# Pacing of the deferred layer-norm steps between attention and FFN work in the fused attention and FFN kernel

A Trainium2 kernel in Tile, reviewed for correctness before it was run.

## The reference

~~~python
import numpy as np
import jax
import jax.numpy as jnp
def _softmax(x, axis=-1):
    return jax.nn.softmax(x, axis=axis)
def _gelu(x):
    return jax.nn.gelu(x, approximate=True)
def _silu(x):
    return jax.nn.silu(x)
def _sigmoid(x):
    return jax.nn.sigmoid(x)
def _layernorm(x, axis=-1, eps=1e-05):
    m = jnp.mean(x, axis=axis, keepdims=True)
    v = jnp.var(x, axis=axis, keepdims=True)
    return (x - m) / jnp.sqrt(v + eps)
def _scatter_add(tgt, idx, src, axis=0):
    return tgt.at[idx].add(src)
def _segment_sum(src, seg, n):
    return jax.ops.segment_sum(src, seg, n)
kernel_name = 'mk_seq_postln_d1_jaxref_r4_7253f3'
def setup_inputs(seed: int=0):
    np.random.seed(seed)
    _w = jnp.asarray
    def _L0_attn_setup():
        import jax, jax.numpy as jnp
        import numpy as np
        B, N, C, H = (4, 2048, 256, 16)
        D = C // H
        EPS = 1e-05
        key = jax.random.key(seed)
        ks = jax.random.split(key, 10)
        s = 1.0 / np.sqrt(C)
        return {'x': jax.random.normal(ks[0], (B, N, C), jnp.float32), 'Wq': jax.random.uniform(ks[1], (C, C), jnp.float32, -s, s), 'bq': jax.random.uniform(ks[2], (C,), jnp.float32, -s, s), 'Wk': jax.random.uniform(ks[3], (C, C), jnp.float32, -s, s), 'bk': jax.random.uniform(ks[4], (C,), jnp.float32, -s, s), 'Wv': jax.random.uniform(ks[5], (C, C), jnp.float32, -s, s), 'bv': jax.random.uniform(ks[6], (C,), jnp.float32, -s, s), 'Wo': jax.random.uniform(ks[7], (C, C), jnp.float32, -s, s), 'bo': jax.random.uniform(ks[8], (C,), jnp.float32, -s, s), 'ln_g': jnp.ones((C,), jnp.float32), 'ln_b': jnp.zeros((C,), jnp.float32)}
    _L0_attn_in = _L0_attn_setup()
    def _L0_ffn_setup():
        import jax, jax.numpy as jnp
        import numpy as np
        LN_EPS = 1e-05
        def layer_norm(x, g, b):
            mu = jnp.mean(x, axis=-1, keepdims=True)
            var = jnp.mean(jnp.square(x - mu), axis=-1, keepdims=True)
            return (x - mu) * jax.lax.rsqrt(var + LN_EPS) * g + b
        def ternary_quant(w):
            scale = 1.0 / jnp.clip(jnp.mean(jnp.abs(w)), 1e-05)
            wq = jnp.clip(jnp.round(w * scale), -1.0, 1.0) / scale
            return w + jax.lax.stop_gradient(wq - w)
        key = jax.random.key(seed)
        ks = jax.random.split(key, 3)
        dim, hidden = (256, 1024)
        B, S = (8, 256)
        x = jax.random.normal(ks[0], (B, S, dim), dtype=jnp.float32)
        w1 = jax.random.normal(ks[1], (hidden, dim), dtype=jnp.float32) * 0.02
        w2 = jax.random.normal(ks[2], (dim, hidden), dtype=jnp.float32) * 0.02
        return {'x': x, 'ln1_g': jnp.ones((dim,), jnp.float32), 'ln1_b': jnp.zeros((dim,), jnp.float32), 'w1': w1, 'b1': jnp.zeros((hidden,), jnp.float32), 'ln2_g': jnp.ones((hidden,), jnp.float32), 'ln2_b': jnp.zeros((hidden,), jnp.float32), 'w2': w2, 'b2': jnp.zeros((dim,), jnp.float32)}
    _L0_ffn_in = _L0_ffn_setup()
    _d = {'L0_attn_x': _L0_attn_in['x'], 'L0_attn_Wq': _L0_attn_in['Wq'], 'L0_attn_bq': _L0_attn_in['bq'], 'L0_attn_Wk': _L0_attn_in['Wk'], 'L0_attn_bk': _L0_attn_in['bk'], 'L0_attn_Wv': _L0_attn_in['Wv'], 'L0_attn_bv': _L0_attn_in['bv'], 'L0_attn_Wo': _L0_attn_in['Wo'], 'L0_attn_bo': _L0_attn_in['bo'], 'L0_attn_ln_g': _L0_attn_in['ln_g'], 'L0_attn_ln_b': _L0_attn_in['ln_b'], 'L0_ffn_ln1_g': _L0_ffn_in['ln1_g'], 'L0_ffn_ln1_b': _L0_ffn_in['ln1_b'], 'L0_ffn_w1': _L0_ffn_in['w1'], 'L0_ffn_b1': _L0_ffn_in['b1'], 'L0_ffn_ln2_g': _L0_ffn_in['ln2_g'], 'L0_ffn_ln2_b': _L0_ffn_in['ln2_b'], 'L0_ffn_w2': _L0_ffn_in['w2'], 'L0_ffn_b2': _L0_ffn_in['b2']}
    _x0 = _d['L0_attn_x']
    _d['L0_attn_x'] = jax.random.normal(jax.random.fold_in(jax.random.key(seed), 1), (8, 1024, 256), dtype=_x0.dtype)
    del _x0
    return _d
def reference(L0_attn_x, L0_attn_Wq, L0_attn_bq, L0_attn_Wk, L0_attn_bk, L0_attn_Wv, L0_attn_bv, L0_attn_Wo, L0_attn_bo, L0_attn_ln_g, L0_attn_ln_b, L0_ffn_ln1_g, L0_ffn_ln1_b, L0_ffn_w1, L0_ffn_b1, L0_ffn_ln2_g, L0_ffn_ln2_b, L0_ffn_w2, L0_ffn_b2):
    def _L0_attn_ref(x, Wq, bq, Wk, bk, Wv, bv, Wo, bo, ln_g, ln_b):
        import jax, jax.numpy as jnp
        import numpy as np
        B, N, C, H = (4, 2048, 256, 16)
        D = C // H
        EPS = 1e-05
        b, n, c = x.shape
        q = x @ Wq.T + bq
        k = x @ Wk.T + bk
        v = x @ Wv.T + bv
        split = lambda z: z.reshape(b, n, H, D).transpose(0, 2, 1, 3)
        q, k, v = (split(q), split(k), split(v))
        q = jax.nn.softmax(q, axis=-1)
        k = jax.nn.softmax(k, axis=-2)
        state = jnp.einsum('bhnd,bhne->bhde', k, v)
        out = jnp.einsum('bhnd,bhde->bhne', q, state)
        out = out.transpose(0, 2, 1, 3).reshape(b, n, c)
        mu = out.mean(-1, keepdims=True)
        var = out.var(-1, keepdims=True)
        out = (out - mu) * jax.lax.rsqrt(var + EPS) * ln_g + ln_b
        return out @ Wo.T + bo
    def _L0_ffn_ref(x, ln1_g, ln1_b, w1, b1, ln2_g, ln2_b, w2, b2):
        import jax, jax.numpy as jnp
        import numpy as np
        LN_EPS = 1e-05
        def layer_norm(x, g, b):
            mu = jnp.mean(x, axis=-1, keepdims=True)
            var = jnp.mean(jnp.square(x - mu), axis=-1, keepdims=True)
            return (x - mu) * jax.lax.rsqrt(var + LN_EPS) * g + b
        def ternary_quant(w):
            scale = 1.0 / jnp.clip(jnp.mean(jnp.abs(w)), 1e-05)
            wq = jnp.clip(jnp.round(w * scale), -1.0, 1.0) / scale
            return w + jax.lax.stop_gradient(wq - w)
        h = layer_norm(x, ln1_g, ln1_b)
        h = jnp.einsum('bsd,hd->bsh', h, ternary_quant(w1)) + b1
        h = jax.nn.gelu(h, approximate=False)
        h = layer_norm(h, ln2_g, ln2_b)
        out = jnp.einsum('bsh,dh->bsd', h, ternary_quant(w2)) + b2
        return out
    x = L0_attn_x
    x = _layernorm(x + _L0_attn_ref(x, L0_attn_Wq, L0_attn_bq, L0_attn_Wk, L0_attn_bk, L0_attn_Wv, L0_attn_bv, L0_attn_Wo, L0_attn_bo, L0_attn_ln_g, L0_attn_ln_b), axis=-1)
    x = _layernorm(x + _L0_ffn_ref(x, L0_ffn_ln1_g, L0_ffn_ln1_b, L0_ffn_w1, L0_ffn_b1, L0_ffn_ln2_g, L0_ffn_ln2_b, L0_ffn_w2, L0_ffn_b2), axis=-1)
    return x
_drawn_inputs = setup_inputs
def setup_inputs(seed=0):
    import zlib
    import numpy as np
    out = dict(_drawn_inputs(seed))
    spreads = {'L0_attn_ln_g': (1.0, 0.2),
     'L0_attn_ln_b': (0.0, 0.1),
     'L0_ffn_ln1_g': (1.0, 0.2),
     'L0_ffn_ln1_b': (0.0, 0.1),
     'L0_ffn_b1': (0.0, 0.1),
     'L0_ffn_ln2_g': (1.0, 0.2),
     'L0_ffn_ln2_b': (0.0, 0.1),
     'L0_ffn_b2': (0.0, 0.1)}
    factors = {'L0_attn_bq': 8.0, 'L0_attn_bk': 8.0}
    for name, (base, spread) in spreads.items():
        noise = np.random.default_rng([zlib.crc32(name.encode()), seed]).standard_normal(out[name].shape)
        drawn = base * np.exp(spread * noise) if base else spread * noise
        out[name] = jnp.asarray(drawn.astype(out[name].dtype))
    for name, factor in factors.items():
        out[name] = (out[name] * factor).astype(out[name].dtype)
    return out
~~~

## The kernel before

This version passed the check below.

~~~python
from contextlib import ExitStack
import concourse.bass as bass
import concourse.tile as tile
from concourse import mybir
from concourse.masks import make_identity
from concourse._compat import with_exitstack
F32 = mybir.dt.float32
I32 = mybir.dt.int32
F32R = mybir.dt.float32r
AF = mybir.ActivationFunctionType
ALU = mybir.AluOpType
AX = mybir.AxisListType
P = 128
EPS = 1e-5
ROUND = 12582912.0
RSQRT_SEED = float(0x5F3759DF)
@with_exitstack
def attn_ffn_postln_kernel(
    ctx: ExitStack,
    tc: tile.TileContext,
    x: bass.AP,
    wqkv: bass.AP,
    wo: bass.AP,
    w1: bass.AP,
    w2: bass.AP,
    rows: bass.AP,
    cols: bass.AP,
    out: bass.AP,
):
    nc = tc.nc
    B, N, C = x.shape
    HID = w1.shape[1]
    D = 16
    H = C // D
    KC = C // P
    HC = HID // P
    NT = N // P
    G = 4
    NB = NT // G
    TB = G * P
    const = ctx.enter_context(tc.tile_pool(name="const", bufs=1))
    xpool = ctx.enter_context(tc.tile_pool(name="xpool", bufs=1))
    small = ctx.enter_context(tc.tile_pool(name="small", bufs=4))
    big = ctx.enter_context(tc.tile_pool(name="big", bufs=1))
    ps = ctx.enter_context(tc.tile_pool(name="ps", bufs=2, space=bass.MemoryType.PSUM))
    wqkv_sb = const.tile([P, KC, 3 * C], F32, name="wqkv_sb")
    wo_sb = const.tile([P, KC, C], F32, name="wo_sb")
    t1 = const.tile([P, KC, HID], F32R, name="t1")
    t2 = const.tile([P, HC, C], F32R, name="t2")
    rows_sb = const.tile([P, 3, C], F32, name="rows_sb")
    cols_sb = const.tile([P, cols.shape[1]], F32, name="cols_sb")
    xs = [xpool.tile([P, NT, C], F32, tag=f"x{b}", name=f"x{b}") for b in range(B)]
    x0 = x[0].rearrange("(p t) c -> p t c", p=P)
    w3 = wqkv.rearrange("(k p) o -> p k o", p=P)
    bkv = const.tile([P, 2 * KC], F32, name="bkv")
    nc.sync.dma_start(xs[0][:, 0:G, :], x0[:, 0:G, :])
    nc.scalar.dma_start(wqkv_sb[:, :, C : 2 * C], w3[:, :, C : 2 * C])
    with nc.allow_non_contiguous_dma("two vectors of 256"):
        nc.gpsimd.dma_start(bkv, rows[C : 3 * C].rearrange("(i p) -> p i", p=P))
    nc.scalar.dma_start(wqkv_sb[:, :, 0:C], w3[:, :, 0:C])
    nc.gpsimd.dma_start(rows_sb[:, 0, :], rows[0:C].partition_broadcast(P))
    nc.sync.dma_start(xs[0][:, G:NT, :], x0[:, G:NT, :])
    nc.scalar.dma_start(cols_sb, cols)
    nc.scalar.dma_start(wo_sb, wo.rearrange("(k p) o -> p k o", p=P))
    nc.scalar.dma_start(wqkv_sb[:, :, 2 * C :], w3[:, :, 2 * C :])
    nc.gpsimd.dma_start(
        rows_sb[:, 1:3, :].rearrange("p a c -> p (a c)"),
        rows[3 * C : 5 * C].partition_broadcast(P),
    )
    for b in range(1, B):
        nc.sync.dma_start(xs[b], x[b].rearrange("(p t) c -> p t c", p=P))
    bq_b, bo_b, b2_b = rows_sb[:, 0, :], rows_sb[:, 1, :], rows_sb[:, 2, :]
    ln_g, ln_b = cols_sb[:, 0:2], cols_sb[:, 2:4]
    ln1_g, ln1_b = cols_sb[:, 4:6], cols_sb[:, 6:8]
    ln2_g, ln2_b = cols_sb[:, 8:16], cols_sb[:, 16:24]
    ident = const.tile([P, P], F32, name="ident")
    make_identity(nc, ident)
    ones = const.tile([P, P], F32, name="ones")
    nc.vector.memset(ones, 1.0)
    mask = const.tile([P, P], F32, name="mask")
    nc.gpsimd.memset(mask, 1.0)
    mask3 = mask.rearrange("p (h d) -> p h d", d=D)
    nc.gpsimd.affine_select(
        out=mask3, in_=mask3, compare_op=ALU.is_ge, fill=0.0, base=0,
        pattern=[[-D, P // D], [0, D]], channel_multiplier=1,
    )
    nc.gpsimd.affine_select(
        out=mask3, in_=mask3, compare_op=ALU.is_ge, fill=0.0, base=D - 1,
        pattern=[[D, P // D], [0, D]], channel_multiplier=-1,
    )
    def finish_all(steps):
        while True:
            try:
                next(steps)
            except StopIteration as end:
                return end.value
    def rsqrt(v, name):
        n = v.shape[1]
        y = small.tile([P, 2 * NT], F32, tag="ny", name=f"ny_{name}")[:, :n]
        t = small.tile([P, 2 * NT], F32, tag="nt", name=f"nt_{name}")[:, :n]
        yi = y.bitcast(I32)
        nc.vector.tensor_scalar(yi, v.bitcast(I32), 1, None, ALU.logical_shift_right)
        yield
        nc.vector.tensor_scalar(yi, yi, -1.0, RSQRT_SEED, ALU.mult, ALU.add)
        for step in range(3):
            yield
            nc.vector.tensor_tensor(t, y, y, ALU.mult)
            yield
            nc.vector.scalar_tensor_tensor(t, t, -0.5, v, ALU.mult, ALU.mult)
            yield
            nc.vector.scalar_tensor_tensor(y, t, 1.5, y, ALU.add, ALU.mult)
        return y
    gs1 = const.tile([P, KC], F32, name="gs1")
    inv2 = const.tile([P, 1], F32, name="inv2")
    brow = const.tile([P, HID], F32R, name="brow")
    ones_r = const.tile([P, P], F32R, name="ones_r")
    g2sum = const.tile([P, C], F32, name="g2sum")
    bout = const.tile([P, C], F32, name="bout")
    nc.vector.memset(ones_r.bitcast(F32), 1.0)
    def quantise(w, t_sb, inv, name):
        t_all = t_sb.rearrange("p a b -> p (a b)")
        n = t_all.shape[1]
        o = min(w.shape[1], 512)
        def pieces(what):
            for k in range(w.shape[0] // P):
                for c in range(0, w.shape[1], o):
                    piece = big.tile([P, TB], F32, tag="hA", bufs=4, name=f"{what}_{name}_{k}_{c}")
                    nc.sync.dma_start(piece[:, :o], w[k * P : (k + 1) * P, c : c + o])
                    yield k * w.shape[1] + c, piece[:, :o]
        def ahead(it):
            last = next(it)
            for piece in it:
                yield last
                last = piece
            yield last
        part = small.tile([P, 8], F32, tag="part", name=f"part_{name}")
        for i, piece in ahead(pieces("wm")):
            yield
            nc.vector.tensor_reduce(
                part[:, i // o : i // o + 1], piece, AX.X, ALU.add, apply_absolute_value=True
            )
        yield
        one = small.tile([P, 1], F32, tag="one", name=f"one_{name}")
        nc.vector.tensor_reduce(one, part[:, : n // o], AX.X, ALU.add)
        yield
        total = ps.tile([P, TB], F32, tag="tp", bufs=2, name=f"total_{name}")
        nc.tensor.matmul(total[:, 0:1], ones, one, start=True, stop=True)
        mean = small.tile([P, 1], F32, tag="mean", name=f"mean_{name}")
        nc.vector.tensor_scalar(mean, total[:, 0:1], 1.0 / (P * n), 1e-5, ALU.mult, ALU.max)
        scale = small.tile([P, 1], F32, tag="scale", name=f"scale_{name}")
        nc.vector.reciprocal(scale, mean)
        nc.vector.reciprocal(inv, scale)
        for i, piece in ahead(pieces("wq")):
            yield
            nc.vector.tensor_scalar(piece, piece, scale, 1.0, ALU.mult, ALU.min)
            nc.vector.tensor_scalar(piece, piece, -1.0, ROUND, ALU.max, ALU.add)
            nc.vector.tensor_scalar(t_all[:, i : i + o], piece, ROUND, None, ALU.subtract)
    def spread(made, cols, vec, name):
        if not made:
            made.append(big.tile([P, HC, P], F32, tag="h0", bufs=2, name=f"col_{name}"))
        for j in cols:
            nc.vector.tensor_scalar(made[0][:, j, :], ones, vec[:, j : j + 1], None, ALU.mult)
        return made[0]
    def prepare1():
        inv1 = const.tile([P, 1], F32, name="inv1")
        yield from quantise(w1, t1, inv1, "w1")
        nc.vector.tensor_scalar(gs1, ln1_g, inv1, None, ALU.mult)
        sel = const.tile([P, 1], F32, name="sel")
        nc.vector.tensor_tensor(sel, ident[:, 0:1], ident[:, 1:2], ALU.subtract)
        for j in range(0, HID, 512):
            yield
            b1_b = big.tile([P, TB], F32, tag="hA", bufs=4, name=f"b1_{j}")
            nc.sync.dma_start(
                b1_b, rows[5 * C + j : 5 * C + j + TB].partition_broadcast(P)
            )
            col = spread([], range(KC), ln1_b, f"1_{j}")
            yield
            pb = ps.tile([P, TB], F32, tag="tp", bufs=2, name=f"pb_{j}")
            for k in range(KC):
                nc.tensor.matmul(
                    pb, col[:, k, :], t1[:, k, j : j + 512].bitcast(F32),
                    start=(k == 0), stop=(k == KC - 1),
                )
            full = b1_b
            nc.vector.scalar_tensor_tensor(full, pb, inv1, b1_b, ALU.mult, ALU.add)
            yield
            hi = big.tile([P, TB], F32R, tag="hA", bufs=4, name=f"hi_{j}")
            nc.vector.tensor_copy(hi, full)
            nc.vector.tensor_scalar(full, full, ident[:, 1:2], None, ALU.mult)
            nc.vector.scalar_tensor_tensor(
                brow[:, j : j + 512], hi.bitcast(F32), sel, full, ALU.mult, ALU.add
            )
    def prepare2():
        yield from quantise(w2, t2, inv2, "w2")
        for i, vec in enumerate((ln2_g, ln2_b)):
            made = []
            for j in range(0, HC, 2):
                yield
                col = spread(made, (j, j + 1), vec, f"2_{i}")
            yield
            pg = ps.tile([P, TB], F32, tag="tp", bufs=2, name=f"ps2_{i}")
            for j in range(HC):
                nc.tensor.matmul(
                    pg[:, 0:C], col[:, j, :], t2[:, j, :].bitcast(F32),
                    start=(j == 0), stop=(j == HC - 1),
                )
            if i == 0:
                nc.vector.tensor_copy(g2sum, pg[:, 0:C])
            else:
                nc.vector.scalar_tensor_tensor(bout, pg[:, 0:C], inv2, b2_b, ALU.mult, ALU.add)
    rs2_all = const.tile([P, B * NT], F32, name="rs2_all")
    wo_c = const.tile([P, KC, C], F32, name="wo_c")
    crow = const.tile([P, C], F32, name="crow")
    def prepare0():
        yield
        col = spread([], range(KC), ln_b, "0")
        pc = ps.tile([P, TB], F32, tag="tp", bufs=2, name="ps_crow")
        for k in range(KC):
            nc.tensor.matmul(
                pc[:, 0:C], col[:, k, :], wo_sb[:, k, :], start=(k == 0), stop=(k == KC - 1)
            )
        nc.vector.tensor_tensor(crow, pc[:, 0:C], bo_b, ALU.add)
        yield
        pm = ps.tile([P, TB], F32, tag="tp", bufs=2, name="ps_mean")
        for k in range(KC):
            nc.vector.tensor_scalar(
                wo_c[:, k, :], wo_sb[:, k, :], ln_g[:, k : k + 1], None, ALU.mult
            )
            nc.tensor.matmul(
                pm[:, 0:C], ones, wo_c[:, k, :], start=(k == 0), stop=(k == KC - 1)
            )
        for k in range(KC):
            nc.vector.scalar_tensor_tensor(
                wo_c[:, k, :], pm[:, 0:C], -1.0 / C, wo_c[:, k, :], ALU.mult, ALU.add
            )
    order = ctx.enter_context(tc.manual_schedule())
    blocks = [(b, g) for b in range(B) for g in range(NB)]
    xT, q, qT, ekT, ek, pa = {}, {}, {}, {}, {}, {}
    mb, z, mx, a0, aT, sT, sm = {}, {}, {}, {}, {}, {}, {}
    ys, mvo = {}, {}
    def x_of(i):
        b, g = blocks[i]
        return xs[b][:, g * G : (g + 1) * G, :]
    def turned(dst, src, k, name):
        pt = ps.tile([P, TB], F32, tag="tp", bufs=2, name=name)
        for t in range(G):
            nc.tensor.transpose(pt[:, t * P : (t + 1) * P], src[:, t, k * P : (k + 1) * P], ident)
        nc.scalar.copy(dst, pt)
    def turn_x(i, k):
        if i >= len(blocks):
            return
        if k == 0:
            xT[i] = big.tile([P, KC, TB], F32, tag="xT", bufs=2, name=f"xT_{i}")
        turned(xT[i][:, k, :], x_of(i), k, f"ptx_{i}_{k}")
    def keys(i, c):
        b, g = blocks[i]
        if g == 0 and c == 0:
            mb[b] = small.tile([P, NB, KC], F32, tag="mb", name=f"mb_{b}")
            z[b] = small.tile([P, NB, KC], F32, tag="z", name=f"z_{b}")
        if c == 0:
            mx[i] = small.tile([P, KC], F32, tag="mx", name=f"mx_{i}")
            ekT[i] = []
        pk = ps.tile([P, TB], F32, tag="w", bufs=4, name=f"pk_{i}_{c}")
        for k in range(KC):
            nc.tensor.matmul(
                pk, wqkv_sb[:, k, C + c * P : C + (c + 1) * P], xT[i][:, k, :],
                start=(k == 0), stop=(k == KC - 1),
            )
        nc.vector.tensor_reduce(mx[i][:, c : c + 1], pk, AX.X, ALU.max)
        ekT[i].append(pk)
    def keys_exp(i):
        b, g = blocks[i]
        nb = small.tile([P, KC], F32, tag="nb", name=f"nb_{i}")
        nc.vector.tensor_tensor(mb[b][:, g, :], mx[i], bkv[:, 0:KC], ALU.add)
        more(1)
        nc.vector.tensor_tensor(nb, bkv[:, 0:KC], mb[b][:, g, :], ALU.subtract)
        dst = big.tile([P, KC, TB], F32, tag="ekT", name=f"ekT_{i}")
        for c in range(KC):
            nc.scalar.activation(
                dst[:, c, :], ekT[i][c], AF.Exp, bias=nb[:, c : c + 1],
                accum_out=z[b][:, g, c : c + 1],
            )
        ekT[i] = dst
    def turn_keys(i, t):
        if t == 0:
            ek[i] = big.tile([P, G, C], F32, tag="ek", name=f"ek_{i}")
        pt = ps.tile([P, TB], F32, tag="tp", bufs=2, name=f"pte_{i}_{t}")
        for n in range(2):
            for c in range(KC):
                nc.tensor.transpose(
                    pt[:, (n * KC + c) * P : (n * KC + c + 1) * P],
                    ekT[i][:, c, (t + n) * P : (t + n + 1) * P], ident,
                )
        nc.scalar.copy(ek[i][:, t : t + 2, :].rearrange("p t c -> p (t c)"), pt)
    def queries(i, t):
        if t == 0:
            q[i] = big.tile([P, G, C], F32, tag="q", bufs=2, name=f"q_{i}")
        pq = ps.tile([P, 2, C], F32, tag="w", bufs=4, name=f"pq_{i}_{t}")
        for n in range(2):
            for k in range(KC):
                nc.tensor.matmul(
                    pq[:, n, :], xT[i][:, k, (t + n) * P : (t + n + 1) * P],
                    wqkv_sb[:, k, 0:C], start=(k == 0), stop=(k == KC - 1),
                )
        nc.vector.tensor_tensor(
            q[i][:, t : t + 2, :], pq, bq_b.unsqueeze(1).to_broadcast([P, 2, C]), ALU.add
        )
    def heads(i):
        return q[i].rearrange("p t (h d) -> p (t h) d", d=D)
    def queries_max(i):
        qm = small.tile([P, G * H], F32, tag="qm", bufs=2, name=f"qm_{i}")
        nc.vector.tensor_reduce(qm, heads(i), AX.X, ALU.max)
        nc.gpsimd.tensor_tensor(
            heads(i), heads(i), qm.unsqueeze(2).to_broadcast([P, G * H, D]), ALU.subtract
        )
    def queries_exp(i):
        nc.scalar.activation(heads(i), heads(i), AF.Exp)
    def queries_sum(i):
        rq = small.tile([P, G * H], F32, tag="rq", bufs=2, name=f"rq_{i}")
        nc.vector.tensor_reduce(rq, heads(i), AX.X, ALU.add)
        more(1)
        nc.vector.reciprocal(rq, rq)
        nc.gpsimd.tensor_tensor(
            heads(i), heads(i), rq.unsqueeze(2).to_broadcast([P, G * H, D]), ALU.mult
        )
    def turn_queries(i, k):
        if not 0 <= i < len(blocks):
            return
        if k == 0:
            qT[i] = big.tile([P, KC, TB], F32, tag="qT", bufs=3, name=f"qT_{i}")
        turned(qT[i][:, k, :], q[i], k, f"ptq_{i}_{k}")
    def keys_x(i, c):
        if c == 0:
            pa[i] = ps.tile([P, KC, C], F32, tag="w", bufs=4, name=f"pa_{i}")
        for t in range(G):
            nc.tensor.matmul(
                pa[i][:, c, :], ek[i][:, t, c * P : (c + 1) * P], x_of(i)[:, t, :],
                start=(t == 0), stop=(t == G - 1),
            )
    def blocks_sum(b):
        m = small.tile([P, KC], F32, tag="m", name=f"m_{b}")
        nc.vector.tensor_tensor(m, mb[b][:, 0, :], mb[b][:, 1, :], ALU.max)
        e = small.tile([P, NB, KC], F32, tag="e", name=f"e_{b}")
        more(1)
        nc.vector.tensor_tensor(
            e, mb[b], m.unsqueeze(1).to_broadcast([P, NB, KC]), ALU.subtract
        )
        nc.scalar.activation(e, e, AF.Exp)
        return e, m
    def blocks_scale(b, e, m):
        nc.vector.tensor_tensor(z[b], z[b], e, ALU.mult)
        more(1)
        nc.vector.tensor_tensor(m, z[b][:, 0, :], z[b][:, 1, :], ALU.add)
        more(1)
        nc.vector.reciprocal(m, m)
        more(1)
        nc.vector.tensor_tensor(e, e, m.unsqueeze(1).to_broadcast([P, NB, KC]), ALU.mult)
        for c in range(KC):
            nc.scalar.activation(
                a0[b][:, c, :], a0[b][:, c, :], AF.Copy, scale=e[:, 0, c : c + 1]
            )
    def blocks_add(b, e):
        for c in range(KC):
            nc.vector.scalar_tensor_tensor(
                a0[b][:, c, :], pa[2 * b + 1][:, c, :], e[:, 1, c : c + 1], a0[b][:, c, :],
                ALU.mult, ALU.add,
            )
    def state_turn(b):
        pt = ps.tile([P, TB], F32, tag="tp", bufs=2, name=f"pta_{b}")
        for k in range(KC):
            for c in range(KC):
                nc.tensor.transpose(
                    pt[:, (k * KC + c) * P : (k * KC + c + 1) * P],
                    a0[b][:, c, k * P : (k + 1) * P], ident,
                )
        aT[b] = big.tile([P, KC, C], F32, tag="aT", name=f"aT_{b}")
        nc.scalar.copy(aT[b].rearrange("p k c -> p (k c)"), pt)
    def state_values(b):
        pst = ps.tile([P, TB], F32, tag="tp", bufs=2, name=f"pst_{b}")
        sT[b] = big.tile([P, KC, P], F32, tag="sT", name=f"sT_{b}")
        for c in range(KC):
            for k in range(KC):
                nc.tensor.matmul(
                    pst[:, c * P : (c + 1) * P],
                    wqkv_sb[:, k, 2 * C + c * P : 2 * C + (c + 1) * P],
                    aT[b][:, k, c * P : (c + 1) * P], start=(k == 0), stop=(k == KC - 1),
                )
        for c in range(KC):
            nc.vector.scalar_tensor_tensor(
                sT[b][:, c, :], pst[:, c * P : (c + 1) * P], bkv[:, KC + c : KC + c + 1],
                mask, ALU.add, ALU.mult,
            )
    def state_out(b, c):
        if c == 0:
            sm[b] = big.tile([P, KC, P + C], F32, tag="sm", name=f"sm_{b}")
        pm = ps.tile([P, TB], F32, tag="tp", bufs=2, name=f"psm_{b}_{c}")
        s0, m0 = (0, P) if c == 0 else (C, 0)
        nc.tensor.transpose(pm[:, s0 : s0 + P], sT[b][:, c, :], ident)
        nc.tensor.matmul(
            pm[:, m0 : m0 + C], sT[b][:, c, :], wo_c[:, c, :], start=True, stop=True
        )
        nc.scalar.copy(sm[b][:, c, :], pm[:, 0 : P + C])
    def attend(i, t):
        if not 0 <= i < len(blocks):
            return
        b, g = blocks[i]
        if g == 0 and t == 0:
            mvo[b] = small.tile([P, NT, 2], F32, tag="mvo", name=f"mvo_{b}")
        if t == 0:
            ys[i] = big.tile([P, G, C], F32, tag="y", bufs=5, name=f"y_{i}")
        po = ps.tile([P, TB], F32, tag="o", bufs=2, name=f"po_{i}_{t}")
        for c in range(KC):
            nc.tensor.matmul(
                po[:, c * P : c * P + P + C], qT[i][:, c, t * P : (t + 1) * P],
                sm[b][:, c, :], start=(c == 0), stop=(c == KC - 1), skip_group_check=True,
            )
        o = big.tile([P, KC, P], F32, tag="o", bufs=4, name=f"o_{i}_{t}")
        nc.scalar.copy(o, po.rearrange("p (i c) -> p i c", c=P)[:, 0:4:3, :])
        nc.scalar.copy(ys[i][:, t, :], po[:, P : P + C])
        st = small.tile([P, 6], F32, tag="sto", name=f"sto_{i}_{t}")
        def rest():
            nc.vector.bn_stats(st, o.rearrange("p i c -> p (i c)"))
            yield
            nc.vector.bn_aggr(mvo[b][:, g * G + t, :], st)
        soon.append(rest())
    def norm(b, tiles):
        xb, n = xs[b], len(tiles)
        lo, hi = tiles[0], tiles[-1] + 1
        v = small.tile([P, 2 * NT], F32, tag="nv", name=f"nvo_{b}_{lo}")[:, :n]
        nc.vector.tensor_scalar(v, mvo[b][:, lo:hi, 1], EPS, None, ALU.add)
        yield
        rs = yield from rsqrt(v, f"o_{b}_{lo}")
        yield
        mv = small.tile([P, NT, 2], F32, tag="mvy", name=f"mvy_{b}_{lo}")[:, :n, :]
        late = []
        for t in tiles:
            nc.vector.scalar_tensor_tensor(
                xb[:, t, :], ys[2 * b + t // G][:, t % G, :], rs[:, t - lo : t - lo + 1],
                xb[:, t, :], ALU.mult, ALU.add,
            )
            yield
            st = small.tile([P, 6], F32, tag="st", name=f"st_y_{b}_{t}")
            nc.vector.bn_stats(st, xb[:, t, :])
            yield
            nc.vector.bn_aggr(mv[:, t - lo, :], st)
            yield
        v = small.tile([P, 2 * NT], F32, tag="nv", name=f"nvy_{b}_{lo}")[:, : 2 * n]
        nc.vector.tensor_scalar(v[:, :n], mv[:, :, 1], EPS, None, ALU.add)
        yield
        nc.vector.tensor_scalar(v[:, n:], mv[:, :, 1], 1.0 + EPS, EPS * EPS, ALU.mult, ALU.add)
        yield
        rs = yield from rsqrt(v, f"y_{b}_{lo}")
        yield
        sh = small.tile([P, NT], F32, tag="shy", name=f"shy_{b}_{lo}")[:, :n]
        nc.vector.scalar_tensor_tensor(sh, mv[:, :, 0], -1.0, rs[:, :n], ALU.mult, ALU.mult)
        rs2 = rs2_all[:, b * NT + lo : b * NT + hi]
        yield
        nc.vector.tensor_tensor(rs2, rs[:, n:], rs[:, :n], ALU.mult)
        yield
        nc.vector.tensor_tensor(rs2, rs2, v[:, :n], ALU.mult)
        for t in tiles:
            yield
            nc.scalar.activation(
                xb[:, t, :], xb[:, t, :], AF.Identity,
                bias=sh[:, t - lo : t - lo + 1], scale=rs[:, t - lo : t - lo + 1],
            )
    SLOTS = len(blocks) * HC
    LEAD = HC + 3
    h0, hT, h, u, pf, mv, rs, sc, ms = {}, {}, {}, {}, {}, {}, {}, {}, {}
    def halves(hi, lo, src, gain):
        nc.scalar.activation(hi, src, AF.Copy, scale=gain)
        nc.vector.scalar_tensor_tensor(lo, src, gain, hi.bitcast(F32), ALU.mult, ALU.subtract)
    def enter(i):
        b, g = blocks[i]
        h0[i] = big.tile([P, G, C], F32, tag="h0", bufs=2, name=f"h0_{i}")
        rs2 = rs2_all[:, b * NT + g * G : b * NT + (g + 1) * G]
        nc.gpsimd.tensor_tensor(
            h0[i], x_of(i), rs2.unsqueeze(2).to_broadcast([P, G, C]), ALU.mult
        )
        nc.gpsimd.tensor_tensor(
            x_of(i), x_of(i), bout.unsqueeze(1).to_broadcast([P, G, C]), ALU.add
        )
    def turn_input(i, k):
        if k == 0:
            tag, bufs = ("xT", 2) if i % 2 == 0 else ("qT", 3)
            hT[i] = [
                big.tile([P, KC, TB], F32R, tag=tag, bufs=bufs, name=f"hT_{i}_{s}")
                for s in range(2)
            ]
        pt = ps.tile([P, TB], F32, tag="tp", bufs=2, name=f"pth_{i}_{k}")
        for t in range(G):
            nc.tensor.transpose(
                pt[:, t * P : (t + 1) * P], h0[i][:, t, k * P : (k + 1) * P], ident
            )
        halves(hT[i][0][:, k, :], hT[i][1][:, k, :], pt, gs1[:, k : k + 1])
    def hidden(m):
        i, t, half = m // HC, m % HC // 2, m % 2
        if half == 0:
            if t == 0:
                h[i] = []
                mv[i] = small.tile([P, 2 * G, 2], F32, tag="mvh", name=f"mvh_{i}")
                if i == 0:
                    nc.vector.memset(mv[i][:, :G, :], 1.0)
            tag, bufs = ("hA", 4) if i % 2 == 0 else ("y", 5)
            h[i].append(big.tile([P, HID], F32, tag=tag, bufs=bufs, name=f"h_{i}_{t}"))
            h[i, t] = small.tile([P, 2], F32, tag="total", name=f"total_{i}_{t}")
        cols_j = slice(half * 512, (half + 1) * 512)
        ph = ps.tile([P, TB], F32, tag="w", bufs=4, name=f"ph_{m}")
        for s in range(2):
            for k in range(KC):
                nc.tensor.matmul(
                    ph, hT[i][s][:, k, t * P : (t + 1) * P], t1[:, k, cols_j],
                    start=(s == 0 and k == 0), stop=False,
                )
        nc.tensor.matmul(ph, ones_r, brow[:, cols_j], start=False, stop=True)
        nc.scalar.activation(
            h[i][t][:, cols_j], ph, AF.Gelu, accum_out=h[i, t][:, half : half + 1]
        )
        if half == 1:
            nc.vector.tensor_scalar(
                mv[i][:, G + t, 0:1], h[i, t][:, 0:1], h[i, t][:, 1:2], -1.0 / HID,
                ALU.add, ALU.mult,
            )
    def squares(i, t):
        sq = big.tile([P, HID], F32, tag="sq", name=f"sq_{i}_{t}")
        nc.scalar.activation(
            sq, h[i][t], AF.Square, bias=mv[i][:, G + t, 0:1], accum_out=mv[i][:, G + t, 1:2]
        )
    def turn(s):
        i, j = s // HC, s % HC
        tag, bufs = (("q", 2), ("ekT", 1), ("q", 2), ("ek", 1))[s % 4]
        u[s] = big.tile([P, 2, TB], F32R, tag=tag, bufs=bufs, name=f"u_{s}")
        pt = ps.tile([P, TB], F32, tag="tp", bufs=2, name=f"pt2_{s}")
        for t in range(G):
            nc.tensor.transpose(
                pt[:, t * P : (t + 1) * P], h[i][t][:, j * P : (j + 1) * P], ident
            )
        halves(u[s][:, 0, :], u[s][:, 1, :], pt, ln2_g[:, j : j + 1])
    def product(s):
        i, j = s // HC, s % HC
        if j == 0:
            pf[i] = [
                ps.tile([P, 2, C], F32, tag="o", bufs=2, name=f"pf_{i}_{n}") for n in range(2)
            ]
        for t in range(G):
            for n in range(2):
                nc.tensor.matmul(
                    pf[i][t // 2][:, t % 2, :], u[s][:, n, t * P : (t + 1) * P], t2[:, j, :],
                    start=(j == 0 and t % 2 == 0 and n == 0),
                    stop=(j == HC - 1 and n == 1), skip_group_check=True,
                )
    def finish(i, mean, rs):
        b, g = blocks[i]
        sh = small.tile([P, G], F32, tag="sh", name=f"sh_{i}")
        nc.vector.scalar_tensor_tensor(sh, mean, -1.0, rs, ALU.mult, ALU.mult)
        for t in range(G):
            x_t = x_of(i)[:, t, :]
            nc.gpsimd.tensor_scalar(
                x_t, x_t, rs[:, t : t + 1], sh[:, t : t + 1], ALU.mult, ALU.add
            )
        nc.sync.dma_start(
            out[b].rearrange("(p t) c -> p t c", p=P)[:, g * G : (g + 1) * G, :], x_of(i)
        )
    def add_mean(i, t):
        x_t = x_of(i)[:, t, :]
        nc.vector.scalar_tensor_tensor(x_t, g2sum, ms[i][:, t : t + 1], x_t, ALU.mult, ALU.add)
    def result_stats(i, t):
        if i == len(blocks) - 1 and t == 0:
            mv[i + 1] = small.tile([P, 2 * G, 2], F32, tag="mvh", name=f"mvh_{i + 1}")
        st = small.tile([P, 6], F32, tag="st", name=f"st_f3_{i}_{t}")
        nc.vector.bn_stats(st, x_of(i)[:, t, :])
        nc.vector.bn_aggr(mv[i + 1][:, t, :], st)
    def norms(s):
        i, j = s // HC, s % HC
        if j in (0, 1) and i > 0:
            result_stats(i - 1, 2 * j)
            result_stats(i - 1, 2 * j + 1)
        if i == len(blocks):
            return
        if j == 2:
            v = small.tile([P, 2 * G], F32, tag="nv", name=f"nv_f_{i}")
            nc.vector.tensor_scalar(v[:, :G], mv[i][:, :G, 1], EPS, None, ALU.add)
            nc.vector.tensor_scalar(v[:, G:], mv[i][:, G:, 1], 1.0 / HID, EPS, ALU.mult, ALU.add)
            rs[i] = finish_all(rsqrt(v, f"f_{i}"))
        if j == 3:
            if i > 0:
                finish(i - 1, mv[i][:, :G, 0], rs[i][:, :G])
            sc[i] = small.tile([P, G], F32, tag="sc", name=f"sc_{i}")
            nc.vector.tensor_scalar(sc[i], rs[i][:, G:], inv2, None, ALU.mult)
            ms[i] = small.tile([P, G], F32, tag="ms", name=f"ms_{i}")
            nc.vector.tensor_tensor(ms[i], sc[i], mv[i][:, G:, 0], ALU.mult)
        if j in (4, 5):
            add_mean(i, 2 * j - 8)
            add_mean(i, 2 * j - 7)
    def outputs(i):
        for t in range(G):
            x_t = x_of(i)[:, t, :]
            nc.vector.scalar_tensor_tensor(
                x_t, pf[i][t // 2][:, t % 2, :], sc[i][:, t : t + 1], x_t, ALU.mult, ALU.add
            )
    def ffn_slots():
        enter(0)
        turn_input(0, 0)
        turn_input(0, 1)
        for s in range(-LEAD, SLOTS):
            yield
            m = s + LEAD
            if m < SLOTS:
                if m % HC == 0 and m // HC + 1 < len(blocks):
                    enter(m // HC + 1)
                hidden(m)
                if m % HC in (5, 6) and m // HC + 1 < len(blocks):
                    turn_input(m // HC + 1, m % HC - 5)
            if 0 <= s + 2 < SLOTS:
                turn(s + 2)
            if m % 2 == 0 and 2 <= m < SLOTS + 2:
                squares((m - 2) // HC, (m - 2) % HC // 2)
            if s >= 0:
                norms(s)
                product(s)
                if s % HC == HC - 1:
                    outputs(s // HC)
        norms(SLOTS)
        norms(SLOTS + 1)
        last = len(blocks) - 1
        v = small.tile([P, 2 * NT], F32, tag="nv", name="nv_last")[:, :G]
        nc.vector.tensor_scalar(v, mv[last + 1][:, :G, 1], EPS, None, ALU.add)
        finish(last, mv[last + 1][:, :G, 0], finish_all(rsqrt(v, "last")))
    def preparations():
        yield from prepare0()
        yield from prepare1()
        yield from prepare2()
    prep, soon, later, slots = preparations(), [], [], ffn_slots()
    def more(n):
        for _ in range(n):
            for queue in (soon, later):
                while queue and next(queue[0], soon) is soon:
                    queue.pop(0)
                if queue:
                    break
    def slot():
        if ffn:
            next(slots, None)
    turn_x(0, 0)
    turn_x(0, 1)
    for i in range(len(blocks) + NB):
        real, ffn = i < len(blocks), i >= len(blocks)
        b, g = i // NB, i % NB
        first = g == 0 and b > 0
        if first:
            blocks_add(b - 1, e)
        if real:
            keys(i, 0)
        more(3)
        turn_x(i + 1, 0)
        if first:
            state_turn(b - 1)
        slot()
        if real:
            keys(i, 1)
            keys_exp(i)
        more(3)
        if first:
            state_values(b - 1)
        slot()
        if real:
            queries(i, 0)
        next(prep, None)
        more(3)
        turn_x(i + 1, 1)
        if g == 1 and real:
            e, m = blocks_sum(b)
        if first:
            state_out(b - 1, 0)
            slot()
            state_out(b - 1, 1)
        else:
            attend(i - NB, 0)
        more(4)
        slot()
        if real:
            queries(i, 2)
            more(1)
            queries_max(i)
        if first:
            attend(i - NB, 0)
        more(4)
        if real:
            turn_keys(i, 0)
        if g == 1 and real:
            blocks_scale(b, e, m)
        attend(i - NB, 1)
        next(prep, None)
        more(4)
        slot()
        if real:
            turn_keys(i, 2)
        turn_queries(i - 1, 0)
        attend(i - NB, 2)
        more(4)
        slot()
        if real:
            queries_exp(i)
            keys_x(i, 0)
        next(prep, None)
        more(4)
        turn_queries(i - 1, 1)
        if real:
            queries_sum(i)
        attend(i - NB, 3)
        more(4)
        slot()
        if real:
            keys_x(i, 1)
            if g == 0:
                a0[b] = big.tile([P, KC, C], F32, tag="a0", bufs=2, name=f"a0_{b}")
                nc.scalar.copy(a0[b], pa[i])
            nc.gpsimd.tensor_tensor(
                x_of(i), x_of(i), crow.unsqueeze(1).to_broadcast([P, G, C]), ALU.add
            )
        more(4)
        if i > 0:
            next(prep, None)
        if b == B:
            later.append(norm(B - 1, range(g * G, (g + 1) * G)))
        elif g == 1 and b > 0:
            later.append(norm(b - 1, range(NT)))
        if i == len(blocks) - 1:
            for _ in prep:
                pass
    for _ in slots:
        more(12)
    more(1000)
_OUT_SHAPE = (8, 1024, 256)
def kernel(**inputs):
    import numpy as _np
    import concourse.bacc as _bacc
    import concourse.tile as _tile
    from concourse import mybir as _mybir
    from concourse.bass_utils import run_bass_kernel_spmd as _run
    a = {name: _np.asarray(v) for name, v in inputs.items()}
    at = {name[len("L0_attn_"):]: v for name, v in a.items() if name.startswith("L0_attn_")}
    ff = {name[len("L0_ffn_"):]: v for name, v in a.items() if name.startswith("L0_ffn_")}
    laid = {
        "x": at["x"],
        "wqkv": _np.concatenate([at["Wq"].T, at["Wk"].T, at["Wv"].T], axis=1),
        "wo": at["Wo"].T,
        "w1": ff["w1"].T,
        "w2": ff["w2"].T,
        "rows": _np.concatenate([at["bq"], at["bk"], at["bv"], at["bo"], ff["b2"], ff["b1"]]),
        "cols": _np.concatenate(
            [at["ln_g"], at["ln_b"], ff["ln1_g"], ff["ln1_b"], ff["ln2_g"], ff["ln2_b"]]
        ).reshape(-1, 128).T,
    }
    nc = _bacc.Bacc("TRN2", target_bir_lowering=False, num_devices=1)
    arrays, args = {}, []
    for name, v in laid.items():
        v = _np.ascontiguousarray(v)
        arrays[f"in_{name}_dram"] = v
        args.append(nc.dram_tensor(f"in_{name}_dram", v.shape, _mybir.dt.from_np(v.dtype), kind="ExternalInput").ap())
    args.append(nc.dram_tensor("out_0_dram", _OUT_SHAPE, _mybir.dt.float32, kind="ExternalOutput").ap())
    with _tile.TileContext(nc) as tc:
        attn_ffn_postln_kernel(tc, *args)
    r = _run(nc, [arrays], core_ids=[0])
    return r.results[0]["out_0_dram"]
~~~

## The change

The change re-paces the instructions that the `norm` generators feed into the hand-ordered schedule. `norm` now yields `True` ahead of each ScalarE normalisation, and `more` ends its batch there, so those activations spread out one per call and do not pile up on ScalarE. In exchange the vector-side budget grows from 4 to 6 steps per call, and from 12 to four batches of 6 per slot in the FFN phase. A final loop drains whatever is still queued.

~~~diff
--- before.py
+++ after.py
@@ -458,9 +458,9 @@
         nc.vector.tensor_tensor(rs2, rs[:, n:], rs[:, :n], ALU.mult)
         yield
         nc.vector.tensor_tensor(rs2, rs2, v[:, :n], ALU.mult)
         for t in tiles:
-            yield
+            yield True
             nc.scalar.activation(
                 xb[:, t, :], xb[:, t, :], AF.Identity,
                 bias=sh[:, t - lo : t - lo + 1], scale=rs[:, t - lo : t - lo + 1],
             )
@@ -633,12 +633,19 @@
     prep, soon, later, slots = preparations(), [], [], ffn_slots()
     def more(n):
         for _ in range(n):
             for queue in (soon, later):
-                while queue and next(queue[0], soon) is soon:
+                while queue:
+                    scalar = next(queue[0], soon)
+                    if scalar is not soon:
+                        break
                     queue.pop(0)
                 if queue:
                     break
+            else:
+                return
+            if scalar:
+                return
     def slot():
         if ffn:
             next(slots, None)
     turn_x(0, 0)
@@ -675,41 +682,41 @@
             slot()
             state_out(b - 1, 1)
         else:
             attend(i - NB, 0)
-        more(4)
+        more(6)
         slot()
         if real:
             queries(i, 2)
             more(1)
             queries_max(i)
         if first:
             attend(i - NB, 0)
-        more(4)
+        more(6)
         if real:
             turn_keys(i, 0)
         if g == 1 and real:
             blocks_scale(b, e, m)
         attend(i - NB, 1)
         next(prep, None)
-        more(4)
+        more(6)
         slot()
         if real:
             turn_keys(i, 2)
         turn_queries(i - 1, 0)
         attend(i - NB, 2)
-        more(4)
+        more(6)
         slot()
         if real:
             queries_exp(i)
             keys_x(i, 0)
         next(prep, None)
-        more(4)
+        more(6)
         turn_queries(i - 1, 1)
         if real:
             queries_sum(i)
         attend(i - NB, 3)
-        more(4)
+        more(6)
         slot()
         if real:
             keys_x(i, 1)
             if g == 0:
@@ -717,9 +724,9 @@
                 nc.scalar.copy(a0[b], pa[i])
             nc.gpsimd.tensor_tensor(
                 x_of(i), x_of(i), crow.unsqueeze(1).to_broadcast([P, G, C]), ALU.add
             )
-        more(4)
+        more(6)
         if i > 0:
             next(prep, None)
         if b == B:
             later.append(norm(B - 1, range(g * G, (g + 1) * G)))
@@ -728,10 +735,12 @@
         if i == len(blocks) - 1:
             for _ in prep:
                 pass
     for _ in slots:
-        more(12)
-    more(1000)
+        for _ in range(4):
+            more(6)
+    while soon or later:
+        more(1)
 _OUT_SHAPE = (8, 1024, 256)
 def kernel(**inputs):
     import numpy as _np
     import concourse.bacc as _bacc
~~~

## The check

The check is the build for the chip, then a run in the instruction-level simulator with its race detector on. The run must end, and the outputs must be finite and agree with the reference within bounds. The ways it can end:

A. it passes
B. a data race: two accesses to the same memory (SBUF, PSUM or DRAM) that nothing orders, a PSUM bank conflict among them
C. a semaphore race: a wait that different increments can meet, or an increment or clear that is not ordered with a wait and can change what the wait sees
D. deadlock or hang: instructions wait on each other for ever, whether the build finds the cycle, the simulator stops, or the run times out
E. NaN or inf turns up in an output or on the way
F. wrong values: finite, but they differ from the reference by more than the check allows
G. a read of memory that was never written or still holds another tile's data, or an access out of bounds
H. the build refuses the kernel: no space, an operand or instruction that the hardware rules do not allow, or a check of the builder such as low-precision accumulation
I. the chip stops the program with an error

## The review, before the run

The arithmetic is untouched. Only the emission order under `tc.manual_schedule()` moves. The risks are therefore a consumer emitted before its `norm` producer, a tile slot wanted before its last reader is emitted, and faulty control flow in `more`.

**`more` itself.** The sentinel is the list `soon`, and the generators yield only `None` or `True`, so `scalar is not soon` separates "yielded" from "ended". The `else: return` belongs to the `for queue` loop and fires only when both queues are empty. `scalar` is therefore bound whenever `if scalar` is reached. No generator calls `more`, so there is no re-entry. `while soon or later: more(1)` always advances, so it ends.

**`mvo` before `norm`.** `soon` is served first. A `rest()` costs one step, because its second step ends and falls through to `later`. Every `attend` is followed by `more(6)`, and `bn_stats` yields `None`, so an early return cannot leave `bn_aggr` behind. `norm` is appended only after the fourth `attend` has been followed by two such calls.

**Length of `norm`, 8 tiles.** Twelve steps cover the first variance and `rsqrt`. Tile t's read of `ys` is at step 13+3t, so the two `y` tiles are last read at steps 22 and 34. Step 52 writes the final `rs2` and yields `True`. Steps 53 to 60 are the activations.

**Steady state.** An even real iteration offers 9+42+3 = 54 steps, less 4 for `rest`, leaving 50. In the next iteration the first `more(3)` reaches step 52. The following eight `more` calls carry one activation each, and step 60 falls in the first `more(1)` of `blocks_scale`. That is before the next `norm` is appended, so no backlog forms.

**Tail.** In iteration 16 (not real) 51−4 = 47 steps run for `norm(6)`. Iteration 17 reaches step 52 in its second call and step 60 in the last `more(6)`, which also starts `norm(7, 0..3)` and leaves it at step 6.

**Tag `y`, 5 slots, shared with odd FFN blocks.** This place deserves the least trust.
- Iteration 16 takes 7 slots and iteration 17 takes 6, so `h_1_0` (m=8) and `h_1_1` (m=10) are first written in iteration 17.
- `y_12` and `y_13` are free after step 34, in iteration 16. Live tiles are then `y_14`, `y_15`, `h_1_0`, `h_1_1`.
- `h_1_2` (m=12) takes the fifth slot.
- `h_1_3` (m=14) needs `y_14` back, which takes step 22 of the 4-tile norm. It stands at step 30 after the first slot of the final loop, one slot before m=14.
- In steady state at most four `y` tiles live.

**Consumers `rs2_all` and `x`.** `enter(12)` comes at m=88 and `enter(14)` at m=104. The two 4-tile norms have 44 steps each and finish within about five slots of the last loop, near m=16. Batches 0 to 5 finish before FFN starts, and `norm(6)` finishes in iteration 17.

**Running earlier.** `norm(b-1)` writes `x` in place. `keys_x` and the `crow` add for that batch were emitted two iterations before.

**Small tags with 4 buffers.** One `norm` is active at a time. It holds at most two tiles of `nv` or `ny`, and FFN `norms` adds one short-lived tile of each every 8 slots. No tag reaches a blocked fifth allocation.

**PSUM and engine rules.** `norm` touches no PSUM bank, so matmul groups and bank sharing keep their order. Consecutive VectorE instructions with a true dependence still need a wait (Trainium skill, "VectorE: DVE Perf Modes"). Tile derives those waits from the new program order.

**Numerics.** The same operations run on the same operands in the same dependence order, so values should match the passing version.

Chances: A 94%, B 1%, C 0.5%, D 2%, E 0.5%, F 1%, G 0.5%, H 0.5%, I 0%.

Forecast: A

## The result

The version passed the check.

## An earlier try

An earlier version of this change deadlocked:

~~~text
DeadlockException: Deadlock detected!
Tile h_1_3_3407 (needed by I-3415, InstActivation from kernel.py::516) is waiting for a slot of tag 'y' of pool 'big' (bufs=5); all of that tag's slots are held by h_1_0_3218, h_1_1_3272, h_1_2_3329, y_14_3049, y_15_3201.
Tile pt2_6_3455 (needed by I-3456, InstMatmult from kernel.py::535) is waiting for a slot of tag 'tp' of pool 'ps' (bufs=2); all of that tag's slots are held by pt2_5_3424, pth_2_1_3416.
If the tiles on a line above must be live at the same time, raise bufs= for their tag or give some of them another tag.
  line 770, in kernel: with _tile.TileContext(nc) as tc:
~~~

From that version to this one:

~~~diff
--- before.py
+++ after.py
@@ -683,7 +683,7 @@
             state_out(b - 1, 1)
         else:
             attend(i - NB, 0)
-        more(4)
+        more(6)
         slot()
         if real:
             queries(i, 2)
@@ -691,31 +691,31 @@
             queries_max(i)
         if first:
             attend(i - NB, 0)
-        more(4)
+        more(6)
         if real:
             turn_keys(i, 0)
         if g == 1 and real:
             blocks_scale(b, e, m)
         attend(i - NB, 1)
         next(prep, None)
-        more(4)
+        more(6)
         slot()
         if real:
             turn_keys(i, 2)
         turn_queries(i - 1, 0)
         attend(i - NB, 2)
-        more(4)
+        more(6)
         slot()
         if real:
             queries_exp(i)
             keys_x(i, 0)
         next(prep, None)
-        more(4)
+        more(6)
         turn_queries(i - 1, 1)
         if real:
             queries_sum(i)
         attend(i - NB, 3)
-        more(4)
+        more(6)
         slot()
         if real:
             keys_x(i, 1)
@@ -725,7 +725,7 @@
             nc.gpsimd.tensor_tensor(
                 x_of(i), x_of(i), crow.unsqueeze(1).to_broadcast([P, G, C]), ALU.add
             )
-        more(4)
+        more(6)
         if i > 0:
             next(prep, None)
         if b == B:
@@ -736,7 +736,8 @@
             for _ in prep:
                 pass
     for _ in slots:
-        more(12)
+        for _ in range(4):
+            more(6)
     while soon or later:
         more(1)
 _OUT_SHAPE = (8, 1024, 256)
~~~

## Which parts matter

Each of these was run through the same check:

- the change without its part at lines 462 to 462 (from `yield`) of the kernel before: passed the check
- the change without its part at lines 637 to 641 (from `while queue and next(queue[0], soon) is soon:`) of the kernel before: passed the check
- the change without its part at lines 679 to 687 (from `more(4)`) of the kernel before: passed the check

## Why

The change moves only the emission order of `norm` steps. It holds because each last read of a shared `y` slot is still written before the tile that needs that slot. The tight place is the tail, where tag `y` (`bufs=5`) serves both the attention outputs and the odd FFN blocks.

**The earlier try.** It already had the early stop and `yield True`, but kept `more(4)` and a final `more(12)`. A norm over 8 tiles takes 60 steps. It yields `True` at steps 52 to 59, so a call that reaches one of them stops there, after at most one activation.
- Iteration 16 gives 37−4 = 33 steps to `norm(6)`. Iteration 17 ends at step 56.
- In the final loop, the `more(12)` after each of the bodies m=12 to m=14 stops after one step. `norm(6)` is at 57 after the body of m=12 and at 58 after m=13.
- At m=14, `hidden` needs `h_1_3`. The first norm of batch 7 has not started, so `y_14` is unread. Its first read is step 13, after the body of m=16.

These are exactly the holders the tool lists: `h_1_0`, `h_1_1`, `h_1_2`, `y_14`, `y_15`.

In code order the waiter, the Gelu into `h_1_3`, comes first, and the `norm` reads that would free `y_14` come later. The same m=14 body calls `turn_input(2, 1)`. Its ScalarE write of `hi` stands behind the Gelu, and its VectorE `lo` reads `hi.bitcast(F32)`. The `norm` reads stand behind `lo` on VectorE.

So the Gelu waits for the reads, and the reads wait for the Gelu. This rests on engines keeping program order under `tc.manual_schedule()`. The tool's `tp` line fits as a consequence, since `pt2_5` and `pth_2_1` are evacuated by ScalarE work behind that Gelu.

**This version.**
- Iteration 16 gives 51−4 = 47 steps. `y_12` and `y_13` are last read at steps 22 and 34.
- Iteration 17 reaches step 52 in its second call. It ends with `norm(6)` finished and the next norm at step 6.
- After the body of m=12, four `more(6)` calls carry that norm to step 30. `y_14` is last read at step 22, so its slot is free one whole body (m=13) before m=14.

With `for _ in range(4)` an early stop costs at most one batch, not the whole slot's budget.

**The left-out parts.**
- Without `yield True`, or without the new body of `more`, no early stop happens. By count the batch-7 norm stands at step 35 before the final loop. Both passed.
- With the first two `more(6)` put back to 4, `norm(6)` ends iteration 17 at step 59. The four batches after m=12 then bring the next norm to step 24, past 22. This passed.

So no single one of these parts is needed for correctness. What broke the earlier try is the early stop together with the old budgets.

**Other places.** `rs2_all` and `x` are finished near m=16, while `enter(12)` comes at m=88. `norm` touches no PSUM. The control flow of `more` is sound, because `else: return` fires only when both queues are empty, and `while soon or later: more(1)` advances every time.

**Not settled.** By count, either half of the repair alone puts step 22 before m=14: the larger main-loop budgets with `more(12)`, or the old budgets with four `more(6)`. Neither was run. No run shows whether the new pacing is faster.

## On a chip

The simulator pass leaves the speed of the new pacing open; nothing shown measures it. Agreement on a chip would need its own comparison. No chip run is shown.

## The review in hindsight

The review was right, and it singled out the right place: "Tag `y`, 5 slots, shared with odd FFN blocks. This place deserves the least trust." The deciding step was to count the norm past its early stops ("leaves it at step 6", then "step 30 after the first slot of the final loop") and compare that with step 22, the last read of `y_14`, before `h_1_3` at m=14. The earlier try deadlocked at exactly that tile and slot, and the same counting method reproduces its listed holders.

Two things were left short. The review did not say why a late read would deadlock rather than merely stall: the `turn_input` in the m=14 body ties VectorE to ScalarE work behind the Gelu. It also did not test how far the budgets could fall before the count failed. That would have shown how much rests on the four batches and the larger budgets once `more` can stop early. Neither gap affects the forecast.

## What to carry to other kernels

When a pump over deferred work gains an early stop, its nominal budget no longer measures progress; recount how many steps each call really advances. In a hand-ordered schedule, check for every shared tag that the last read of the old tile is written before the first write of the tile that needs its slot, especially in the tail where phases share slots. If an early stop must stay, several small batches per trip can lose less to it than one large batch of the same total.
